# Moving one tile gather in every 27 quads from the Pool queue to row-by-row loads on the sync engine, with the edge loops of two engines unrolled

A Trainium2 kernel in raw Bass, reviewed for correctness before it was run.

## The reference

~~~python
import numpy as np
import jax
import jax.numpy as jnp
def _softmax(x, axis=-1):
    return jax.nn.softmax(x, axis=axis)
def _gelu(x):
    return jax.nn.gelu(x, approximate=True)
def _silu(x):
    return jax.nn.silu(x)
def _sigmoid(x):
    return jax.nn.sigmoid(x)
def _layernorm(x, axis=-1, eps=1e-05):
    m = jnp.mean(x, axis=axis, keepdims=True)
    v = jnp.var(x, axis=axis, keepdims=True)
    return (x - m) / jnp.sqrt(v + eps)
def _scatter_add(tgt, idx, src, axis=0):
    return tgt.at[idx].add(src)
def _segment_sum(src, seg, n):
    return jax.ops.segment_sum(src, seg, n)
kernel_name = 'mk_gnn_resnorm_d1_gnn_r8_23a17b'
def setup_inputs(seed: int=0):
    np.random.seed(seed)
    _w = jnp.asarray
    def _rec_inputs():
        import jax
        import jax.numpy as jnp
        _gk = jax.random.key(seed)
        x = -0.000202 + 1 * jax.random.normal(jax.random.fold_in(_gk, 1), (12500, 160), jnp.float32)
        src = jax.random.randint(jax.random.fold_in(_gk, 2), (400000,), 0, 12500, jnp.int32)
        dst = jax.random.randint(jax.random.fold_in(_gk, 3), (400000,), 0, 12500, jnp.int32)
        _o = jnp.argsort(dst, stable=True)
        src = src[_o]
        dst = dst[_o]
        edge_attr_4 = 0.0012443 + 1.0001 * jax.random.normal(jax.random.fold_in(_gk, 12), (400000, 4), jnp.float32)
        edge_attr_64 = 0.000127647 + 1.00004 * jax.random.normal(jax.random.fold_in(_gk, 13), (400000, 64), jnp.float32)
        node_vec1 = jax.random.uniform(jax.random.fold_in(_gk, 14), (12500, 1), jnp.float32, 0.0, 1)
        return (x, src, dst, edge_attr_4, edge_attr_64, node_vec1)
    x, src, dst, edge_attr_4, edge_attr_64, node_vec1 = _rec_inputs()
    def _L0_gnn_setup():
        import jax, jax.numpy as jnp
        import numpy as np
        N, E = (5000, 80000)
        S_IN, V_IN = (64, 32)
        S_MID, V_MID = (96, 128)
        S_OUT, V_OUT = (96, 32)
        R = 64
        FC_HID = 64
        W_NUMEL = 64 + 64 + 32 + 32 + 32
        NUM_NEIGHBORS = 16.0
        def _inv(d):
            return 1.0 / jnp.sqrt(jnp.float32(d))
        def _forward(node_features, node_attr, edge_attr, edge_scalars, lin1_ws, lin1_wv, fc_w1, fc_w2, sc_ws, sc_wv, lin2_ws, lin2_wv, edge_src, edge_dst):
            n = node_features.shape[0]
            s = node_features[:, :S_IN]
            v = node_features[:, S_IN:].reshape(n, V_IN, 3)
            a = node_attr
            sc_s = s @ sc_ws * a * _inv(S_IN)
            sc_v = jnp.einsum('nci,cd->ndi', v, sc_wv) * a[:, :, None] * _inv(V_IN)
            h_s = s @ lin1_ws * a * _inv(S_IN)
            h_v = jnp.einsum('nci,cd->ndi', v, lin1_wv) * a[:, :, None] * _inv(V_IN)
            hid = jax.nn.silu(edge_scalars @ fc_w1 * _inv(R))
            w = hid @ fc_w2 * _inv(FC_HID)
            w1, w2, w3, w4, w5 = jnp.split(w, [64, 128, 160, 192], axis=-1)
            es = h_s[edge_src]
            ev = h_v[edge_src]
            e0 = edge_attr[:, :1]
            e1 = edge_attr[:, 1:4]
            m_s1 = w1 * es * e0
            m_s2 = w4 * jnp.einsum('eci,ei->ec', ev, e1) * _inv(3)
            m_v1 = (w2 * es)[:, :, None] * e1[:, None, :]
            m_v2 = w3[:, :, None] * ev * e0[:, :, None]
            m_v3 = w5[:, :, None] * jnp.cross(ev, e1[:, None, :]) * _inv(2)
            mid_s = jnp.concatenate([m_s1, m_s2], axis=-1)
            mid_v = jnp.concatenate([m_v1, m_v2, m_v3], axis=1)
            inv_nn = 1.0 / jnp.sqrt(jnp.float32(NUM_NEIGHBORS))
            agg_s = jax.ops.segment_sum(mid_s, edge_dst, num_segments=n) * inv_nn
            agg_v = jax.ops.segment_sum(mid_v, edge_dst, num_segments=n) * inv_nn
            o_s = agg_s @ lin2_ws * a * _inv(S_MID)
            o_v = jnp.einsum('nci,cd->ndi', agg_v, lin2_wv) * a[:, :, None] * _inv(V_MID)
            pre_s = sc_s + o_s
            pre_v = sc_v + o_v
            scalars = jax.nn.silu(pre_s[:, :64])
            gates = jax.nn.sigmoid(pre_s[:, 64:96])
            gated = gates[:, :, None] * pre_v
            return jnp.concatenate([scalars, gated.reshape(n, 3 * V_OUT)], axis=-1)
        key = jax.random.key(seed)
        ks = jax.random.split(key, 13)
        return {'node_features': jax.random.normal(ks[0], (N, S_IN + 3 * V_IN), jnp.float32), 'node_attr': jnp.ones((N, 1), jnp.float32), 'edge_src': jax.random.randint(ks[1], (E,), 0, N), 'edge_dst': jax.random.randint(ks[2], (E,), 0, N), 'edge_attr': jax.random.normal(ks[3], (E, 4), jnp.float32), 'edge_scalars': jax.random.normal(ks[4], (E, R), jnp.float32), 'lin1_ws': jax.random.normal(ks[5], (S_IN, S_IN), jnp.float32), 'lin1_wv': jax.random.normal(ks[6], (V_IN, V_IN), jnp.float32), 'fc_w1': jax.random.normal(ks[7], (R, FC_HID), jnp.float32), 'fc_w2': jax.random.normal(ks[8], (FC_HID, W_NUMEL), jnp.float32), 'sc_ws': jax.random.normal(ks[9], (S_IN, S_OUT), jnp.float32), 'sc_wv': jax.random.normal(ks[10], (V_IN, V_OUT), jnp.float32), 'lin2_ws': jax.random.normal(ks[11], (S_MID, S_OUT), jnp.float32), 'lin2_wv': jax.random.normal(ks[12], (V_MID, V_OUT), jnp.float32)}
    _L0_gnn_all = _L0_gnn_setup()
    _L0_gnn_in = {k: v for k, v in _L0_gnn_all.items() if k in ('lin1_ws', 'lin1_wv', 'fc_w1', 'fc_w2', 'sc_ws', 'sc_wv', 'lin2_ws', 'lin2_wv')}
    del _L0_gnn_all
    return {'x': x, 'src': src, 'dst': dst, 'edge_attr_4': edge_attr_4, 'edge_attr_64': edge_attr_64, 'node_vec1': node_vec1, 'L0_gnn_lin1_ws': _L0_gnn_in['lin1_ws'], 'L0_gnn_lin1_wv': _L0_gnn_in['lin1_wv'], 'L0_gnn_fc_w1': _L0_gnn_in['fc_w1'], 'L0_gnn_fc_w2': _L0_gnn_in['fc_w2'], 'L0_gnn_sc_ws': _L0_gnn_in['sc_ws'], 'L0_gnn_sc_wv': _L0_gnn_in['sc_wv'], 'L0_gnn_lin2_ws': _L0_gnn_in['lin2_ws'], 'L0_gnn_lin2_wv': _L0_gnn_in['lin2_wv']}
def reference(x, src, dst, edge_attr_4, edge_attr_64, node_vec1, L0_gnn_lin1_ws, L0_gnn_lin1_wv, L0_gnn_fc_w1, L0_gnn_fc_w2, L0_gnn_sc_ws, L0_gnn_sc_wv, L0_gnn_lin2_ws, L0_gnn_lin2_wv):
    import jax
    import jax.numpy as jnp
    def _L0_gnn_ref(node_features, node_attr, edge_src, edge_dst, edge_attr, edge_scalars, lin1_ws, lin1_wv, fc_w1, fc_w2, sc_ws, sc_wv, lin2_ws, lin2_wv):
        import jax, jax.numpy as jnp
        import numpy as np
        N, E = (5000, 80000)
        S_IN, V_IN = (64, 32)
        S_MID, V_MID = (96, 128)
        S_OUT, V_OUT = (96, 32)
        R = 64
        FC_HID = 64
        W_NUMEL = 64 + 64 + 32 + 32 + 32
        NUM_NEIGHBORS = 16.0
        def _inv(d):
            return 1.0 / jnp.sqrt(jnp.float32(d))
        def _forward(node_features, node_attr, edge_attr, edge_scalars, lin1_ws, lin1_wv, fc_w1, fc_w2, sc_ws, sc_wv, lin2_ws, lin2_wv, edge_src, edge_dst):
            n = node_features.shape[0]
            s = node_features[:, :S_IN]
            v = node_features[:, S_IN:].reshape(n, V_IN, 3)
            a = node_attr
            sc_s = s @ sc_ws * a * _inv(S_IN)
            sc_v = jnp.einsum('nci,cd->ndi', v, sc_wv) * a[:, :, None] * _inv(V_IN)
            h_s = s @ lin1_ws * a * _inv(S_IN)
            h_v = jnp.einsum('nci,cd->ndi', v, lin1_wv) * a[:, :, None] * _inv(V_IN)
            hid = jax.nn.silu(edge_scalars @ fc_w1 * _inv(R))
            w = hid @ fc_w2 * _inv(FC_HID)
            w1, w2, w3, w4, w5 = jnp.split(w, [64, 128, 160, 192], axis=-1)
            es = h_s[edge_src]
            ev = h_v[edge_src]
            e0 = edge_attr[:, :1]
            e1 = edge_attr[:, 1:4]
            m_s1 = w1 * es * e0
            m_s2 = w4 * jnp.einsum('eci,ei->ec', ev, e1) * _inv(3)
            m_v1 = (w2 * es)[:, :, None] * e1[:, None, :]
            m_v2 = w3[:, :, None] * ev * e0[:, :, None]
            m_v3 = w5[:, :, None] * jnp.cross(ev, e1[:, None, :]) * _inv(2)
            mid_s = jnp.concatenate([m_s1, m_s2], axis=-1)
            mid_v = jnp.concatenate([m_v1, m_v2, m_v3], axis=1)
            inv_nn = 1.0 / jnp.sqrt(jnp.float32(NUM_NEIGHBORS))
            agg_s = jax.ops.segment_sum(mid_s, edge_dst, num_segments=n) * inv_nn
            agg_v = jax.ops.segment_sum(mid_v, edge_dst, num_segments=n) * inv_nn
            o_s = agg_s @ lin2_ws * a * _inv(S_MID)
            o_v = jnp.einsum('nci,cd->ndi', agg_v, lin2_wv) * a[:, :, None] * _inv(V_MID)
            pre_s = sc_s + o_s
            pre_v = sc_v + o_v
            scalars = jax.nn.silu(pre_s[:, :64])
            gates = jax.nn.sigmoid(pre_s[:, 64:96])
            gated = gates[:, :, None] * pre_v
            return jnp.concatenate([scalars, gated.reshape(n, 3 * V_OUT)], axis=-1)
        return _forward(node_features, node_attr, edge_attr, edge_scalars, lin1_ws, lin1_wv, fc_w1, fc_w2, sc_ws, sc_wv, lin2_ws, lin2_wv, edge_src, edge_dst)
    x = _layernorm(x + _L0_gnn_ref(x, node_vec1, src, dst, edge_attr_4, edge_attr_64, L0_gnn_lin1_ws, L0_gnn_lin1_wv, L0_gnn_fc_w1, L0_gnn_fc_w2, L0_gnn_sc_ws, L0_gnn_sc_wv, L0_gnn_lin2_ws, L0_gnn_lin2_wv), axis=-1)
    return x
_drawn_inputs = setup_inputs
def setup_inputs(seed=0):
    import zlib
    import numpy as np
    out = dict(_drawn_inputs(seed))
    spreads = {}
    factors = {}
    for name, (base, spread) in spreads.items():
        noise = np.random.default_rng([zlib.crc32(name.encode()), seed]).standard_normal(out[name].shape)
        drawn = base * np.exp(spread * noise) if base else spread * noise
        out[name] = jnp.asarray(drawn.astype(out[name].dtype))
    for name, factor in factors.items():
        out[name] = (out[name] * factor).astype(out[name].dtype)
    return out
~~~

## The kernel before

This version passed the check below.

Parts that the change does not touch are left out, as marked.

~~~python
from contextlib import ExitStack
import numpy as np
import concourse.bass as bass
from concourse import mybir
F32 = mybir.dt.float32
I32 = mybir.dt.int32
ALU = mybir.AluOpType
ACT = mybir.ActivationFunctionType
AX = mybir.AxisListType
ds = bass.ds
P = 128
N, E = 12500, 400000
S, V, HID = 64, 32, 64
F = S + 3 * V
SO = S + V
WN = 2 * S + 3 * V
PW = 14 * V
K4 = 4
AW = F
TW = AW - P
EPS = 1e-5
TILES = 3128
EP = TILES * P
QT = 4
QUADS = TILES // QT
W = 32
W8 = 8
CHECKS = 9
RING = 8
ROUNDS = QUADS // RING
REST = QUADS - ROUNDS * RING
GROUP = 2
QE = QT * P
CH = QE // 2
E4_ROUNDS = 12
E4_FIRST = E4_ROUNDS * RING * QT
E4_PIECES = 8
E4_PIECE = (TILES - E4_FIRST) // E4_PIECES
assert E4_FIRST + E4_PIECES * E4_PIECE == TILES and REST % 2 == 0
NBLK = (N + P - 1) // P
LASTN = N - (NBLK - 1) * P
CB = 4
AGG_ROWS = 99 * P
SPARE = N + W
W_ORDER = [(64, 64), (192, 32), (160, 32), (128, 32), (0, 64)]
B5X, B4Z, B2A, B5Y, B2B, B4X, B5Z, B4Y, B3X, B1A = 0, 1, 2, 3, 4, 5, 6, 8, 9, 12
PICK = [(B3X, 1), (B2A, 1), (B5X, 2), (B5X, 1)]
CHUNKS = K4 * F // P
C_W = HID ** -0.5 * 16.0 ** -0.5
C_S = C_W * SO ** -0.5
C_V = C_W * P ** -0.5
def lin2_rows():
    rows = []
    for k in range(K4):
        first, step = PICK[k]
        for j in range(5):
            block, a = first + step * j, k - 1
            if block in (B1A, B1A + 1):
                rows.append((block - B1A, None, C_S))
            elif block in (B4X, B4Y, B4Z):
                assert (B4X, B4Y, B4Z)[a] == block
                rows.append((2, None, C_S * 3 ** -0.5))
            elif block in (B2A, B2B):
                rows.append((int(block == B2B), a, C_V))
            elif block in range(B3X, B3X + 3):
                rows.append((2, block - B3X, C_V))
            else:
                c = (B5X, B5Y, B5Z).index(block)
                i = 3 - a - c
                rows.append((3, i, C_V * 2 ** -0.5 * (1 if (c - i) % 3 == 1 else -1)))
    return rows
class Shared:
    pass
def picked(prod, k):
    first, step = PICK[k]
    if step == 1:
        return prod[:, V * first:V * (first + 5)]
    return prod[:, V * first:V * (first + 5 * step)].rearrange("p (b s c) -> p b s c", s=step, c=V)[:, :, 0, :]
def setup_block(nc, io, m):
    with ExitStack() as ctx:
        def sb(name, shape, dt=F32):
            return ctx.enter_context(nc.sbuf_tensor(name, shape, dt))
        def sem(name):
            return ctx.enter_context(nc.semaphore(name))
        SLOTS = 4
# ... lines 86 to 88 left out
        arow = sb("arow", [NBLK, P])
        iot = sb("iot", [P, P], I32)
        iotf = sb("iotf", [P, P])
        iotk = sb("iotk", [P, K4], I32)
        iotp = sb("iotp", [1, 2, P], I32)
        rowp = sb("rowp", [1, 2, P])
        place = sb("place", [P, 2])
        far = sb("far", [P, K4])
        dist = sb("dist", [P, W])
        iotw = sb("iotw", [P, W], I32)
        ones = sb("ones", [P, P])
        l1v = sb("l1v", [P, V])
# ... lines 101 to 115 left out
        psh = [ctx.enter_context(nc.psum_tensor(f"psh{i}", [P, 2, 512], F32)) for i in range(2)]
        psp = ctx.enter_context(nc.psum_tensor("psp", [P, 512], F32))
        psa = ctx.enter_context(nc.psum_tensor("psa", [P, 512], F32))
        psf = ctx.enter_context(nc.psum_tensor("psf", [P, 512], F32))
# ... lines 120 to 162 left out
        def _(sp):
# ... lines 164 to 169 left out
            def load_x(c, chunk, width):
                sp.dma_start(xa[:, c, 0:width], io["xT"][0:P, ds(chunk * (CB * P), width)]).then_inc(s_xin[c], 16)
                sp.dma_start(xz[:, c, :], io["xzT"][:, ds(chunk * P, P)]).then_inc(s_xin[c], 16)
            for c in range(SLOTS):
                load_x(c, c, CB * P)
            sp.dma_start(m.dst[:], io["dstT"]).then_inc(s_dst, 16)
            sp.dma_start(tbase[:], io["tile_base"].to_broadcast([P, TILES])).then_inc(s_dst, 16)
            with sp.Fori(1, rounds) as i:
                for c in range(SLOTS):
# ... lines 179 to 183 left out
            sp.dma_start(m.e4[:, 0:E4_FIRST, :], io["e4T"][:, 0:E4_FIRST, :]).then_inc(s_edge, 16)
            sp.dma_start(m.src[:], io["srcT"]).then_inc(s_edge, 16)
            for c in range(SLOTS):
                sp.wait_ge(s_hout[c], 16 * (rounds + (2 if c == 0 else 0)))
            sp.wait_ge(s_edge, 32)
        @block.gpsimd
        def _(pool):
# ... lines 191 to 194 left out
            nc.gpsimd.iota(iotw[:], pattern=[[1, W]], base=0, channel_multiplier=0).then_inc(s_iota, 1)
            nc.gpsimd.iota(iotr[:], pattern=[[P, ROUNDS - 1]], base=P, channel_multiplier=0).then_inc(s_iota, 1)
            nc.gpsimd.iota(m.spare[:], pattern=[[1, 1]], base=SPARE, channel_multiplier=1).then_inc(s_iota, 1)
        @block.vector
# ... lines 199 to 292 left out
        def _(pe):
# ... lines 294 to 314 left out
            for c in range(SLOTS):
                chunk(c, 0, [P] * CB, 32, c >= 2)
            with pe.Fori(1, rounds) as i:
                for c in range(SLOTS):
                    chunk(c, i, [P] * CB, 32 * (i + 1), True)
# ... lines 320 to 323 left out
        def _(act):
            for dst, src in loads:
                act.dma_start(dst, src).then_inc(s_w, 16)
            act.wait_ge(s_fc, 1)
            for dst, src in late:
                act.dma_start(dst, src).then_inc(s_w, 16)
            act.wait_ge(s_a, 1)
            def chunk(c, i, first):
                if not first:
                    act.wait_ge(s_hout[c], 16 * i)
                at = SLOTS * i + c
                for b in range(CB):
                    if b % 2 == 0:
                        act.wait_ge(s_hps, CB * at + b + 2)
                        act.sem_inc(s_tick, 1)
                    nc.scalar.activation(hrow[:, c, b, :], psh[c % 2][:, b // 2, F * (b % 2):F * (b % 2) + F], ACT.Copy,
                                         scale=m.a[:, ds(at * CB + b, 1)]).then_inc(s_hcp, 1)
                act.wait_ge(s_hcp, CB * (at + 1))
                act.dma_start(m.h[ds(at * (CB * P), CB * P), :].rearrange("(b p) f -> p b f", p=P),
                              hrow[:, c, :, :]).then_inc(s_hout[c], 16)
            for c in range(SLOTS):
                chunk(c, 0, True)
            with act.Fori(1, rounds) as i:
                for c in range(SLOTS):
                    chunk(c, i, False)
            act.wait_ge(s_hout[0], 16 * rounds)
            done = CB * chunks
            for b, width in enumerate([P, LASTN]):
                act.wait_ge(s_hps, done + 2)
                nc.scalar.activation(hrow[0:width, 0, b, :], psh[0][0:width, 0, F * b:F * b + F], ACT.Copy,
                                     scale=m.a[0:width, done + b:done + b + 1]).then_inc(s_hcp, 1)
            act.wait_ge(s_hcp, done + 2)
            act.dma_start(m.h[done * P:done * P + P, :], hrow[:, 0, 0, :]).then_inc(s_hout[0], 16)
            act.dma_start(m.h[done * P + P:N, :], hrow[0:LASTN, 0, 1, :]).then_inc(s_hout[0], 16)
def edge_block(nc, io, m):
    with ExitStack() as ctx:
        def sb(name, shape, dt=F32):
            return ctx.enter_context(nc.sbuf_tensor(name, shape, dt))
        def sem(name):
            return ctx.enter_context(nc.semaphore(name))
        es = sb("es", [P, 2 * CH])
        hid = sb("hid", [P, 2 * CH])
        idx = sb("idx", [P, 1], I32)
        rows = sb("rows", [P, RING * QT, F])
        prod = sb("prod", [P, 2, QT, PW])
        hot = sb("hot", [P, 2, 2 * QT, W8])
        sel = sb("sel", [P, 2, QT, K4, W8])
        tsum = sb("tsum", [P, 2, PW])
        shifts = sb("shifts", [P, 2, 2, K4, W])
        aggsb = sb("aggsb", [P, 2, AW])
        ag = sb("nag", [P, K4 * AW])
        xr = sb("nxr", [P, F])
        xs = sb("nxs", [S, P])
        xv = sb("nxv", [3 * V, P])
        turned = sb("turned", [P, CHUNKS, P])
        act_s = sb("act_s", [P, S])
        tanh_g = sb("tanh_g", [P, V])
        vec_s = sb("vec_s", [P, 3 * V])
        gate = sb("gate", [P, V])
        y = sb("y", [P, F])
        yn = sb("yn", [P, F])
        stats = sb("stats", [P, 6])
        aggr = sb("aggr", [P, 2])
        rstd = sb("rstd", [P, 1])
        dstrow = sb("dstrow", [P, P], I32)
        same = sb("same", [P, P])
        before = sb("before", [P, P])
        nbefore = sb("nbefore", [P, 2])
        rowf = sb("rowf", [P, 2])
        row = sb("row", [P, 1], I32)
        gsel = sb("gsel", [P, K4, P])
        gsum = sb("gsum", [P, K4 * AW])
        psw = [ctx.enter_context(nc.psum_tensor(f"psw{b}", [P, QT, 256], F32)) for b in range(2)]
        psx = ctx.enter_context(nc.psum_tensor("psx", [P, 2 * CH], F32))
        pst = [ctx.enter_context(nc.psum_tensor(f"pst_e{b}", [P, 512], F32)) for b in range(2)]
        psg = ctx.enter_context(nc.psum_tensor("psg", [P, 512], F32))
        e4_loaded = sem("e4_loaded")
        es_loaded = sem("es_loaded")
        hid_summed = sem("hid_summed")
        hid_ready = sem("hid_ready")
        w_ready = sem("w_ready")
        loads_seen = sem("loads_seen")
        rows_loaded = [sem(f"rows_loaded{u}") for u in range(RING)]
        hot_ready = sem("hot_ready")
        prod_ready = sem("prod_ready")
        shifts_ready = sem("shifts_ready")
        tiles_summed = sem("tiles_summed")
        tsum_copied = sem("tsum_copied")
        quad_summed = sem("quad_summed")
        agg_copied = sem("agg_copied")
        agg_stored = [sem(f"agg_stored{b}") for b in range(2)]
        n_in = [sem(f"n_in{c}") for c in range(3)]
        n_turned = sem("n_turned")
        n_freed = sem("n_freed")
        n_lin = sem("n_lin")
        n_gate = sem("n_gate")
        n_mul = sem("n_mul")
        n_res = sem("n_res")
        n_stats = sem("n_stats")
        n_aggr = sem("n_aggr")
        n_var = sem("n_var")
        n_std = sem("n_std")
# ... lines 426 to 446 left out
        def weigh(out, w, vec, blocks, frm, axes, n):
            out = out[:, :, V * blocks[0]:V * blocks[0] + 3 * V * len(blocks)] if len(blocks) > 1 and blocks[1] - blocks[0] == 3 \
                else out[:, :, V * blocks[0]:V * blocks[0] + V * len(blocks)]
            if len(blocks) > 1 and blocks[1] - blocks[0] == 3:
                out = out.rearrange("p t (i s c) -> p t i s c", s=3, c=V)[:, :, :, 0, :]
            else:
                out = out.rearrange("p t (i c) -> p t i c", c=V)
            w_part = w[:, :, frm:frm + V].unsqueeze(2).to_broadcast([P, n, len(blocks), V])
            ev = vec[:, :, S + V * axes.start:S + V * axes.stop].rearrange("p t (i c) -> p t i c", c=V)
            return nc.vector.tensor_tensor(out, w_part, ev, ALU.mult)
        def all_products(out, w, vec, n):
            weigh(out, w, vec, (B5X, B5Y, B5Z), S, range(0, 3), n)
# ... lines 459 to 463 left out
            nc.vector.tensor_tensor(w2, w[:, :, 0:S].rearrange(halves, c=V), vec[:, :, 0:S].rearrange(halves, c=V), ALU.mult)
            return nc.vector.tensor_tensor(out[:, :, V * B1A:V * B1A + S], w[:, :, S + 3 * V:WN], vec[:, :, 0:S], ALU.mult)
        main_bufs = (ag[:], xr[:], xs[:], xv[:])
        def spare_bufs(v):
            flat = rows[:, 16 * v:16 * v + K4, :].rearrange("p k f -> p (k f)")
            return flat, rows[:, 16 * v + 4, :], rows[0:S, 16 * v + 5, 0:P], rows[0:3 * V, 16 * v + 6, 0:P]
        @block.sync
        def _(sp):
            miss = sp.value_load(m.misses[0:1, 0:1], min_val=0, max_val=CHECKS * P)
            def quad(q, i, b, free):
                at = sp.value_load(m.base[0:1, ds(q, 1)], min_val=0, max_val=N - 1)
                sp.wait_ge(agg_copied, q + 1)
                sp.sem_inc(loads_seen, 1)
                if b:
                    sp.wait_ge(agg_stored[0], 16 * (i + 1))
                elif free:
                    sp.wait_ge(agg_stored[1], 16 * i)
                sp.sem_inc(loads_seen, 1)
                sp.dma_start(m.agg[ds(at, W), :].rearrange("n (k c) -> k n c", k=K4),
                             aggsb[:, b, :]).then_inc(agg_stored[b], 16)
            def node_load(k, width, bufs, c, free):
                if free:
                    sp.wait_ge(n_res, k)
                sp.sem_inc(loads_seen, 1)
                nodes, r = ds(k * P, width), slice(0, width)
                sp.dma_start(bufs[0][r, :], m.agg[nodes, :]).then_inc(n_in[c], 16)
                sp.dma_start(bufs[1][r, :], io["x"][nodes, :]).then_inc(n_in[c], 16)
                sp.dma_start(bufs[2][:, r], io["xT"][0:S, nodes]).then_inc(n_in[c], 16)
                sp.dma_start(bufs[3][:, r], io["xT"][S:F, nodes]).then_inc(n_in[c], 16)
            def node_store(k, width):
                sp.wait_ge(n_norm, k + 1)
                sp.sem_inc(loads_seen, 1)
                sp.dma_start(io["out"][ds(k * P, width), :], yn[0:width, :]).then_inc(n_out, 16)
            def round_of(R, quads, first, loading, storing):
                for u in range(quads):
                    quad(R * RING + u, R * (RING // 2) + u // 2, u % 2, not first or u >= 2)
                    if loading and u == 1:
                        node_load(R - 2, P, main_bufs, 0, storing)
                    if storing and u == RING - 1:
                        node_store(R - 3, P)
            with sp.If(miss == 0):
                round_of(0, RING, True, False, False)
                round_of(1, RING, False, False, False)
                round_of(2, RING, False, True, False)
                with sp.Fori(3, ROUNDS) as R:
                    round_of(R, RING, False, True, True)
                round_of(ROUNDS, REST, False, True, True)
                for b in range(2):
                    sp.wait_ge(agg_stored[b], 16 * (QUADS // 2))
                node_load(NBLK - 2, P, spare_bufs(0), 1, False)
                node_load(NBLK - 1, LASTN, spare_bufs(1), 2, False)
                for k in range(ROUNDS - 3, NBLK):
                    node_store(k, P if k < NBLK - 1 else LASTN)
                sp.wait_ge(n_out, 16 * NBLK)
            with sp.Else():
                sp.wait_ge(g_zero, 1)
                with sp.Fori(0, AGG_ROWS // P) as b:
                    sp.dma_start(m.agg[ds(b * P, P), :], gsum[:]).then_inc(g_cleared, 16)
                sp.wait_ge(g_cleared, 16 * (AGG_ROWS // P))
                def tile(q, u, first):
                    if not first:
                        sp.wait_ge(g_added, 16 * (QT * q + u))
                        sp.sem_inc(loads_seen, 1)
                    h = S * (u % 2)
                    sp.dma_start(es[0:S, 0:P], io["esP"][h:h + S, ds(q * CH + P * (u // 2), P)]).then_inc(g_es, 16)
                    sp.dma_start(dstrow[:], io["dst"][ds(QT * q + u, 1), :].to_broadcast([P, P])).then_inc(g_dst, 16)
                for u in range(QT):
                    tile(0, u, u == 0)
                with sp.Fori(1, QUADS) as q:
                    for u in range(QT):
                        tile(q, u, False)
                sp.wait_ge(g_added, 16 * TILES)
                node_load(0, P, main_bufs, 0, False)
                with sp.Fori(1, NBLK - 1) as k:
                    node_store(k - 1, P)
                    node_load(k, P, main_bufs, 0, True)
                node_store(NBLK - 2, P)
                node_load(NBLK - 1, LASTN, main_bufs, 0, True)
                node_store(NBLK - 1, LASTN)
                sp.wait_ge(n_out, 16 * NBLK)
        @block.gpsimd
        def _(pool):
            miss = pool.value_load(m.misses[0:1, 0:1], min_val=0, max_val=CHECKS * P)
            def gather(q, j, summed):
                u = q % RING
                if summed:
                    pool.wait_ge(tiles_summed, summed)
                t = q * QT + j
                nc.gpsimd.indirect_dma_start(
                    out=rows[:, u * QT + j, :], out_offset=None, in_=m.h,
                    in_offset=bass.IndirectOffsetOnAxis(ap=m.src[:, t:t + 1], axis=0)).then_inc(rows_loaded[u], 16)
            with pool.If(miss == 0):
                for q in range(QUADS):
                    for j in range(QT):
                        gather(q, j, max(0, q - 2) if j == 0 and q % GROUP == 0 and q >= GROUP else 0)
            with pool.Else():
                with pool.Fori(0, TILES) as t:
                    pool.wait_ge(g_idx, t + 1)
                    pool.sem_inc(g_seen, 1)
                    nc.gpsimd.indirect_dma_start(
                        out=rows[:, 0, :], out_offset=None, in_=m.h,
                        in_offset=bass.IndirectOffsetOnAxis(ap=idx[:, 0:1], axis=0)).then_inc(g_rows, 16)
                    pool.wait_ge(g_copy, t + 1)
                    pool.sem_inc(g_seen, 1)
                    nc.gpsimd.indirect_dma_start(
                        out=m.agg, out_offset=bass.IndirectOffsetOnAxis(ap=row[:, 0:1], axis=0),
                        in_=gsum[:], in_offset=None, compute_op=ALU.add).then_inc(g_added, 16)
        @block.scalar
        def _(act):
            miss = act.value_load(m.misses[0:1, 0:1], min_val=0, max_val=CHECKS * P)
            def load(r):
                act.dma_start(es[:], io["esP"][:, ds(r * (2 * CH), 2 * CH)]).then_inc(es_loaded, 16)
            def activate(r, free, following):
                act.wait_ge(hid_summed, r + 1)
# ... lines 578 to 580 left out
                if following:
                    load(r + 1)
            def copy_out(q, i, b, free):
                act.wait_ge(quad_summed, q + 1)
# ... lines 585 to 593 left out
            def node_copy(k, width):
                act.wait_ge(n_turned, 2 * k + 1)
                src = psx[:, 0:4 * P].rearrange("p (c n) -> p c n", c=4)[:, :, 0:width]
                nc.scalar.activation(turned[:, 0:4, 0:width], src, ACT.Copy).then_inc(n_freed, 1)
            def node_copy_last(k, width):
                act.wait_ge(n_turned, 2 * k + 2)
                nc.scalar.activation(turned[:, 4, 0:width], psx[:, 0:width], ACT.Copy).then_inc(n_freed, 1)
            def node_gates(k, width):
                r, col = slice(0, width), ds(k, 1)
                act.wait_ge(n_lin, k + 1)
                act.sem_inc(n_tick, 1)
# ... lines 605 to 627 left out
            with act.If(miss == 0):
# ... lines 629 to 635 left out
                round_of(2, RING, False, True, False)
                with act.Fori(3, ROUNDS) as R:
                    round_of(R, RING, False, True, True)
                round_of(ROUNDS, REST, False, True, True)
                copy_out(QUADS - 1, QUADS // 2 - 1, 1, True)
                node_copy_last(ROUNDS - 2, P)
                node_gates(ROUNDS - 2, P)
                node_std(ROUNDS - 3, P)
                node_std(ROUNDS - 2, P)
                for k in (NBLK - 2, NBLK - 1):
                    width = P if k < NBLK - 1 else LASTN
                    node_copy(k, width)
                    node_copy_last(k, width)
                    node_gates(k, width)
                    node_std(k, width)
            with act.Else():
                for q in range(E4_PIECES):
                    tiles = slice(E4_FIRST + q * E4_PIECE, E4_FIRST + (q + 1) * E4_PIECE)
                    act.dma_start(m.e4[:, tiles, :], io["e4T"][:, tiles, :]).then_inc(e4_loaded, 16)
                with act.Fori(0, TILES) as t:
                    act.wait_ge(g_hid, t + 1)
                    nc.scalar.activation(hid[0:S, 0:P], psx[0:S, 0:P], ACT.Silu,
                                         scale=HID ** -0.5).then_inc(g_act, 1)
                    act.wait_ge(g_sum, t + 1)
                    for h, bank in enumerate(pst):
                        ins = nc.scalar.activation(gsum[:, 2 * AW * h:2 * AW * h + 2 * AW], bank[:, 0:2 * AW], ACT.Copy)
                    ins.then_inc(g_copy, 1)
                def node_all(k, width):
# ... lines 664 to 666 left out
                    node_std(k, width)
                with act.Fori(0, NBLK - 1) as k:
                    node_all(k, P)
                node_all(NBLK - 1, LASTN)
        @block.vector
        def _(dve):
            miss = dve.value_load(m.misses[0:1, 0:1], min_val=0, max_val=CHECKS * P)
            def window_hits(I, u):
                tiles = ds((I * RING + u) * QT, 2 * QT)
                nc.vector.tensor_tensor(
                    hot[:, u // 2 % 2, :, :], m.win[:, 0:W8].unsqueeze(1).to_broadcast([P, 2 * QT, W8]),
                    m.local[:, tiles].unsqueeze(2).to_broadcast([P, 2 * QT, W8]), ALU.is_equal).then_inc(hot_ready, 1)
            def products(I, u, first):
                q = I * RING + u
                b = u % 2
                if not first:
                    dve.wait_ge(tiles_summed, q - 1)
                if b == 0:
                    window_hits(I, u)
                if b == 0:
                    dve.wait_ge(hot_ready, RING // 2 * I + u // 2 + 1)
                nc.vector.tensor_tensor(
                    sel[:, b, :, :, :], hot[:, u // 2 % 2, QT * b:QT * b + QT, :].unsqueeze(2).to_broadcast([P, QT, K4, W8]),
                    m.e4[:, ds(q * QT, QT), :].unsqueeze(3).to_broadcast([P, QT, K4, W8]), ALU.mult)
                dve.wait_ge(w_ready, q + 1)
                dve.wait_ge(rows_loaded[u], 16 * QT * (I + 1))
                vec = rows[:, QT * u:QT * u + QT, :]
                all_products(prod[:, b, :, :], psw[b], vec, QT).then_inc(prod_ready, 1)
                if not first:
                    dve.wait_ge(quad_summed, q - 1)
                nc.vector.tensor_tensor(
                    shifts[:, b, :, :, :].rearrange("p h k n -> p h (k n)"),
                    m.shift[:].rearrange("p k n -> p (k n)").unsqueeze(1).to_broadcast([P, 2, P]),
                    m.off[:, ds(q, 1), :].rearrange("p o h -> p (o h)").unsqueeze(2).to_broadcast([P, 2, P]),
                    ALU.is_equal).then_inc(shifts_ready, 1)
            def node_residual(k, width, x_rows, following):
                r = slice(0, width)
                vec = y[r, S:F].rearrange("p (d i) -> p d i", i=3)
                dve.wait_ge(n_freed, 3 * k + 3)
                if following:
                    dve.wait_ge(n_norm, k)
                nc.vector.tensor_scalar(gate[r, :], tanh_g[r, :], 0.5, 0.5, ALU.mult, ALU.add).then_inc(n_gate, 1)
                nc.vector.tensor_tensor(y[r, 0:S], act_s[r, :], x_rows[r, 0:S], ALU.add)
                dve.wait_ge(n_gate, k + 1)
# ... lines 711 to 738 left out
                node_variance(k, width)
                node_normalise(k, width, stored)
            def round_of(R, quads, first, finishing, stored):
                for u in range(quads):
                    products(R, u, first and u < 2)
                    if finishing and u == 2:
                        node_residual(R - 3, P, xr, stored)
                    if finishing and u == 3:
                        node_stats(R - 3, P)
                    if finishing and u == 4:
                        node_moments(R - 3, P)
                    if finishing and u == 5:
                        node_variance(R - 3, P)
                    if finishing and u == 7:
                        node_normalise(R - 3, P, stored)
            with dve.If(miss == 0):
                nc.vector.memset(prod[:, :, :, V * 7:V * 8], 0.0)
                round_of(0, RING, True, False, False)
                with dve.Fori(1, 3) as I:
                    round_of(I, RING, False, False, False)
                round_of(3, RING, False, True, False)
                with dve.Fori(4, E4_ROUNDS) as I:
                    round_of(I, RING, False, True, True)
                dve.wait_ge(e4_loaded, 16 * E4_PIECES)
                with dve.Fori(E4_ROUNDS, ROUNDS) as I:
                    round_of(I, RING, False, True, True)
                round_of(ROUNDS, REST, False, True, True)
                node_normalise(ROUNDS - 3, P, True)
                node_all(ROUNDS - 2, P, xr, True)
                node_all(NBLK - 2, P, spare_bufs(0)[1], True)
                node_all(NBLK - 1, LASTN, spare_bufs(1)[1], True)
            with dve.Else():
                nc.vector.memset(gsum[:], 0.0).then_inc(g_zero, 1)
                dve.wait_ge(e4_loaded, 16 * E4_PIECES)
                STEPS = 6
                with dve.Fori(0, TILES) as t:
                    step = [0]
                    def then(ins):
                        ins.then_inc(g_step, 1)
                        step[0] += 1
                        dve.wait_ge(g_step, t * STEPS + step[0])
                    dve.wait_ge(g_es, 16 * (t + 1))
                    dve.wait_ge(g_dst, 16 * (t + 1))
                    nc.vector.tensor_tensor(same[:], dstrow[:], m.dst[:, ds(t, 1)].to_broadcast([P, P]), ALU.is_equal).then_inc(g_step, 1)
                    step[0] += 1
                    nc.vector.tensor_copy(idx[:, 0:1], m.src[:, ds(t, 1)]).then_inc(g_idx, 1)
                    dve.wait_ge(g_step, t * STEPS + step[0])
                    then(nc.vector.tensor_tensor(before[:], same[:], m.earlier[:], ALU.mult))
                    then(nc.vector.tensor_reduce(nbefore[:, 0:1], before[:], AX.X, ALU.max))
                    then(nc.vector.tensor_tensor(rowf[:, 0:1], m.spare[:], m.dst[:, ds(t, 1)], ALU.subtract))
                    then(nc.vector.tensor_tensor(rowf[:, 1:2], rowf[:, 0:1], nbefore[:, 0:1], ALU.mult))
                    then(nc.vector.tensor_tensor(row[:], rowf[:, 1:2], m.dst[:, ds(t, 1)], ALU.add))
                    for k in range(K4):
                        nc.vector.tensor_tensor(gsel[:, k, :], same[:], m.e4[:, ds(t, 1), k].to_broadcast([P, P]), ALU.mult)
                    dve.wait_ge(g_w, t + 1)
                    dve.wait_ge(g_rows, 16 * (t + 1))
                    one, w, vec = prod[:, 0, 0:1, :], psw[0][:, 0:1, :], rows[:, 0:1, :]
                    all_products(one, w, vec, 1).then_inc(g_prod, 1)
                node_all(0, P, xr, False)
                with dve.Fori(1, NBLK - 1) as k:
                    node_all(k, P, xr, True)
                node_all(NBLK - 1, LASTN, xr, True)
        @block.tensor
        def _(pe):
            miss = pe.value_load(m.misses[0:1, 0:1], min_val=0, max_val=CHECKS * P)
            def hidden(r):
                pe.wait_ge(es_loaded, 16 * (r + 1))
                nc.tensor.matmul(psx[:], m.fc1[:], es[:], start=True, stop=True).then_inc(hid_summed, 1)
            def weights(r, b):
                if b == 0:
                    pe.wait_ge(hid_ready, r + 1)
                for c in range(2):
                    both = psw[b][:, 2 * c:2 * c + 2, :].rearrange("p t w -> p (t w)")
                    at = CH * b + P * c
                    ins = nc.tensor.matmul(both[:, 0:256 + WN], hid[:, at:at + P], m.fc2[:], start=True, stop=True)
                ins.then_inc(w_ready, 1)
            def sum_tiles(q, b):
                pe.wait_ge(prod_ready, q + 1)
                for j in range(QT):
                    ins = nc.tensor.matmul(pst[b][W * j:W * j + W, 0:PW], sel[:, b, j, :, :], prod[:, b, j, :],
# ... lines 819 to 846 left out
            def round_of(R, quads, first, turning, gating):
                rest = quads < RING
                for u in range(quads):
# ... lines 850 to 852 left out
                    if b == 0 and not (rest and u == quads - 2):
                        if gating and u in (0, 2):
                            pe.wait_ge(n_freed, 3 * R - (6 if u else 7))
                        if turning and u == 6:
                            pe.wait_ge(n_freed, 3 * R - 5)
# ... lines 858 to 885 left out
            with pe.Else():
                with pe.Fori(0, QUADS) as q:
                    for u in range(QT):
# ... lines 889 to 894 left out
                        for k in range(K4):
                            at = AW * (k % 2)
                            ins = nc.tensor.matmul(pst[k // 2][:, at:at + AW], gsel[:, k, :], picked(prod[:, 0, 0, :], k),
                                                   start=True, stop=True, skip_group_check=True)
                        ins.then_inc(g_sum, 1)
# ... lines 900 to 905 left out
                node_all(0, P, False)
                with pe.Fori(1, NBLK - 1) as k:
                    node_all(k, P, True)
                node_all(NBLK - 1, LASTN, True)
def build(nc, io):
    with ExitStack() as ctx:
        def sb(name, shape, dt=F32):
            return ctx.enter_context(nc.sbuf_tensor(name, shape, dt))
        m = Shared()
        m.h = nc.dram_tensor("h_table", (N, F), F32).ap()
        m.agg = nc.dram_tensor("agg_table", (AGG_ROWS, K4 * AW), F32).ap()
        m.src = sb("src_cols", [P, TILES], I32)
        m.dst = sb("dst_cols", [P, TILES], I32)
        m.local = sb("dst_in_window", [P, TILES])
        m.e4 = sb("e4_cols", [P, TILES, K4])
        m.base = sb("window_base", [1, QUADS], I32)
        m.off = sb("tile_offset", [P, QUADS, 2])
        m.misses = sb("misses", [1, 1], I32)
        m.a = sb("a_cols", [P, NBLK])
        m.ahalf = sb("a_half", [P, NBLK])
# ... lines 926 to 928 left out
        m.shift = sb("shift", [P, K4, W])
        m.spare = sb("spare", [P, 1], I32)
        m.fc1 = sb("fc1", [P, P])
        m.fc2 = sb("fc2", [P, 256 + WN])
        m.mscs = sb("mscs", [S, SO])
        m.mscv = sb("mscv", [3 * V, 3 * V])
        m.w5 = sb("w5", [P, CHUNKS, 2 * SO])
        setup_block(nc, io, m)
        edge_block(nc, io, m)
def kernel(x, src, dst, edge_attr_4, edge_attr_64, node_vec1, L0_gnn_lin1_ws, L0_gnn_lin1_wv, L0_gnn_fc_w1,
           L0_gnn_fc_w2, L0_gnn_sc_ws, L0_gnn_sc_wv, L0_gnn_lin2_ws, L0_gnn_lin2_wv):
    import concourse.bacc as bacc
    from concourse.bass_utils import run_bass_kernel_spmd
    x, src, dst = np.asarray(x), np.asarray(src), np.asarray(dst)
    e4, es = np.asarray(edge_attr_4), np.asarray(edge_attr_64)
    def padded(x, row):
        return np.concatenate([x, np.repeat(row, EP - E, axis=0)])
    src, dst = padded(src, src[-1:]), padded(dst, dst[-1:])
    e4, es = padded(e4, np.zeros_like(e4[:1])), padded(es, np.zeros_like(es[:1]))
    xT = np.concatenate([x[:, :S].T, x[:, S:].reshape(N, V, 3).transpose(2, 1, 0).reshape(3 * V, N)])
    chunks = -(-NBLK // CB)
    xz = np.concatenate([xT[P:F], np.zeros((V, chunks * CB * P - N), xT.dtype)], axis=1)
    arrays = {
        "x": x, "xT": xT, "xzT": xz.reshape(V, chunks, CB, P).transpose(2, 0, 1, 3).reshape(CB * V, chunks * P),
        "srcT": src.reshape(TILES, P).T, "dstT": dst.reshape(TILES, P).T, "dst": dst.reshape(TILES, P),
        "tile_base": dst.reshape(TILES, P)[:, 0:1].T,
        "e4T": e4.reshape(TILES, P, K4).transpose(1, 0, 2),
        "esP": es.reshape(QUADS, 2, 2, P, S).transpose(2, 4, 0, 1, 3).reshape(2 * S, QUADS * CH),
        "node_vec": node_vec1, "lin1_ws": L0_gnn_lin1_ws, "lin1_wv": L0_gnn_lin1_wv, "fc_w1": L0_gnn_fc_w1,
        "fc_w2": L0_gnn_fc_w2, "sc_ws": L0_gnn_sc_ws, "sc_wv": L0_gnn_sc_wv, "lin2_ws": L0_gnn_lin2_ws,
        "lin2_wv": L0_gnn_lin2_wv,
    }
    nc = bacc.Bacc("TRN2", target_bir_lowering=False, num_devices=1)
    io, launch = {}, {}
    for name, a in arrays.items():
        a = np.ascontiguousarray(a)
        launch[f"in_{name}"] = a
        io[name] = nc.dram_tensor(f"in_{name}", a.shape, mybir.dt.from_np(a.dtype), kind="ExternalInput").ap()
    io["out"] = nc.dram_tensor("out", (N, F), F32, kind="ExternalOutput").ap()
    build(nc, io)
    return run_bass_kernel_spmd(nc, [launch], core_ids=[0]).results[0]["out"]
~~~

## The change

The Pool engine's indirect gathers pace the edge phase, so the sync engine takes over one tile of 128 rows in every 27 quads. It loads the source indices into registers sixteen at a time and issues five single-row DMAs per quad into a double-buffered `fetched` tile. It then copies the finished tile into its ring slot five quads before it is needed. Index rows are prefetched one fetch ahead, and the vector engine waits on a reduced gather count plus `fetch_placed`. The sync and vector loops become Python loops so that each quad's number is known at build time.

~~~diff
--- before.py
+++ after.py
@@ -45,8 +45,18 @@
 W_ORDER = [(64, 64), (192, 32), (160, 32), (128, 32), (0, 64)]
 B5X, B4Z, B2A, B5Y, B2B, B4X, B5Z, B4Y, B3X, B1A = 0, 1, 2, 3, 4, 5, 6, 8, 9, 12
 PICK = [(B3X, 1), (B2A, 1), (B5X, 2), (B5X, 1)]
 CHUNKS = K4 * F // P
+ROWS_A_TURN = 5
+LOADED = 16
+FETCH_TURNS = -(-P // ROWS_A_TURN)
+FETCH_EVERY = FETCH_TURNS + 1
+FETCH_FIRST = 2 * RING
+FETCH_AHEAD = 5
+FETCHED = {q: n for n, q in enumerate(range(FETCH_FIRST + FETCH_TURNS + FETCH_AHEAD, QUADS - RING, FETCH_EVERY))}
+FETCH_TILE = QT - 1
+def gathers_before(q):
+    return sum(QT - (p in FETCHED) for p in range(q % RING, q + 1, RING))
 C_W = HID ** -0.5 * 16.0 ** -0.5
 C_S = C_W * SO ** -0.5
 C_V = C_W * P ** -0.5
 def lin2_rows():
@@ -364,8 +374,10 @@
         es = sb("es", [P, 2 * CH])
         hid = sb("hid", [P, 2 * CH])
         idx = sb("idx", [P, 1], I32)
         rows = sb("rows", [P, RING * QT, F])
+        picks = sb("picks", [1, 2, P], I32)
+        fetched = sb("fetched", [P, 2, F])
         prod = sb("prod", [P, 2, QT, PW])
         hot = sb("hot", [P, 2, 2 * QT, W8])
         sel = sb("sel", [P, 2, QT, K4, W8])
         tsum = sb("tsum", [P, 2, PW])
@@ -403,8 +415,11 @@
         hid_ready = sem("hid_ready")
         w_ready = sem("w_ready")
         loads_seen = sem("loads_seen")
         rows_loaded = [sem(f"rows_loaded{u}") for u in range(RING)]
+        picks_loaded = sem("picks_loaded")
+        rows_fetched = [sem(f"rows_fetched{b}") for b in range(2)]
+        fetch_placed = sem("fetch_placed")
         hot_ready = sem("hot_ready")
         prod_ready = sem("prod_ready")
         shifts_ready = sem("shifts_ready")
         tiles_summed = sem("tiles_summed")
@@ -480,8 +495,39 @@
                     sp.wait_ge(agg_stored[1], 16 * i)
                 sp.sem_inc(loads_seen, 1)
                 sp.dma_start(m.agg[ds(at, W), :].rearrange("n (k c) -> k n c", k=K4),
                              aggsb[:, b, :]).then_inc(agg_stored[b], 16)
+            pick = [sp.alloc_register(f"pick{i}") for i in range(LOADED)]
+            def fetch_turn(turn):
+                n, part = divmod(turn - FETCH_FIRST, FETCH_EVERY)
+                if turn < FETCH_FIRST or n >= len(FETCHED):
+                    return
+                b = n % 2
+                quad_of = FETCH_FIRST + FETCH_TURNS + FETCH_AHEAD + n * FETCH_EVERY
+                if part == 0:
+                    if n >= 2:
+                        sp.wait_ge(fetch_placed, 16 * (n - 1))
+                    t = quad_of * QT + FETCH_TILE
+                    if n == 0:
+                        sp.dma_start(picks[:, b, :], io["src"][t:t + 1, :]).then_inc(picks_loaded, 16)
+                    if n + 1 < len(FETCHED):
+                        t += FETCH_EVERY * QT
+                        sp.dma_start(picks[:, 1 - b, :], io["src"][t:t + 1, :]).then_inc(picks_loaded, 16)
+                    if n == 0:
+                        sp.wait_ge(picks_loaded, 32)
+                    else:
+                        sp.wait_ge(picks_loaded, 16 * (n + 1))
+                if part < FETCH_TURNS:
+                    for p in range(part * ROWS_A_TURN, min(P, (part + 1) * ROWS_A_TURN)):
+                        if p % LOADED == 0:
+                            sp.load(pick, picks[:, b, p:p + LOADED])
+                        at = sp.snap(pick[p % LOADED], min_val=0, max_val=N - 1)
+                        sp.dma_start(fetched[p:p + 1, b, :], m.h[ds(at, 1), :]).then_inc(rows_fetched[b], 16)
+                else:
+                    u = quad_of % RING
+                    sp.wait_ge(rows_fetched[b], 16 * P * (n // 2 + 1))
+                    sp.wait_ge(prod_ready, quad_of - RING + 1)
+                    sp.dma_start(rows[:, u * QT + FETCH_TILE, :], fetched[:, b, :]).then_inc(fetch_placed, 16)
             def node_load(k, width, bufs, c, free):
                 if free:
                     sp.wait_ge(n_res, k)
                 sp.sem_inc(loads_seen, 1)
@@ -496,17 +542,18 @@
                 sp.dma_start(io["out"][ds(k * P, width), :], yn[0:width, :]).then_inc(n_out, 16)
             def round_of(R, quads, first, loading, storing):
                 for u in range(quads):
                     quad(R * RING + u, R * (RING // 2) + u // 2, u % 2, not first or u >= 2)
+                    fetch_turn(R * RING + u)
                     if loading and u == 1:
                         node_load(R - 2, P, main_bufs, 0, storing)
                     if storing and u == RING - 1:
                         node_store(R - 3, P)
             with sp.If(miss == 0):
                 round_of(0, RING, True, False, False)
                 round_of(1, RING, False, False, False)
                 round_of(2, RING, False, True, False)
-                with sp.Fori(3, ROUNDS) as R:
+                for R in range(3, ROUNDS):
                     round_of(R, RING, False, True, True)
                 round_of(ROUNDS, REST, False, True, True)
                 for b in range(2):
                     sp.wait_ge(agg_stored[b], 16 * (QUADS // 2))
@@ -554,8 +601,10 @@
                     in_offset=bass.IndirectOffsetOnAxis(ap=m.src[:, t:t + 1], axis=0)).then_inc(rows_loaded[u], 16)
             with pool.If(miss == 0):
                 for q in range(QUADS):
                     for j in range(QT):
+                        if q in FETCHED and j == FETCH_TILE:
+                            continue
                         gather(q, j, max(0, q - 2) if j == 0 and q % GROUP == 0 and q >= GROUP else 0)
             with pool.Else():
                 with pool.Fori(0, TILES) as t:
                     pool.wait_ge(g_idx, t + 1)
@@ -688,9 +737,11 @@
                 nc.vector.tensor_tensor(
                     sel[:, b, :, :, :], hot[:, u // 2 % 2, QT * b:QT * b + QT, :].unsqueeze(2).to_broadcast([P, QT, K4, W8]),
                     m.e4[:, ds(q * QT, QT), :].unsqueeze(3).to_broadcast([P, QT, K4, W8]), ALU.mult)
                 dve.wait_ge(w_ready, q + 1)
-                dve.wait_ge(rows_loaded[u], 16 * QT * (I + 1))
+                dve.wait_ge(rows_loaded[u], 16 * gathers_before(q))
+                if q in FETCHED:
+                    dve.wait_ge(fetch_placed, 16 * (FETCHED[q] + 1))
                 vec = rows[:, QT * u:QT * u + QT, :]
                 all_products(prod[:, b, :, :], psw[b], vec, QT).then_inc(prod_ready, 1)
                 if not first:
                     dve.wait_ge(quad_summed, q - 1)
@@ -753,15 +804,15 @@
                         node_normalise(R - 3, P, stored)
             with dve.If(miss == 0):
                 nc.vector.memset(prod[:, :, :, V * 7:V * 8], 0.0)
                 round_of(0, RING, True, False, False)
-                with dve.Fori(1, 3) as I:
+                for I in range(1, 3):
                     round_of(I, RING, False, False, False)
                 round_of(3, RING, False, True, False)
-                with dve.Fori(4, E4_ROUNDS) as I:
+                for I in range(4, E4_ROUNDS):
                     round_of(I, RING, False, True, True)
                 dve.wait_ge(e4_loaded, 16 * E4_PIECES)
-                with dve.Fori(E4_ROUNDS, ROUNDS) as I:
+                for I in range(E4_ROUNDS, ROUNDS):
                     round_of(I, RING, False, True, True)
                 round_of(ROUNDS, REST, False, True, True)
                 node_normalise(ROUNDS - 3, P, True)
                 node_all(ROUNDS - 2, P, xr, True)
@@ -949,9 +1000,9 @@
     chunks = -(-NBLK // CB)
     xz = np.concatenate([xT[P:F], np.zeros((V, chunks * CB * P - N), xT.dtype)], axis=1)
     arrays = {
         "x": x, "xT": xT, "xzT": xz.reshape(V, chunks, CB, P).transpose(2, 0, 1, 3).reshape(CB * V, chunks * P),
-        "srcT": src.reshape(TILES, P).T, "dstT": dst.reshape(TILES, P).T, "dst": dst.reshape(TILES, P),
+        "srcT": src.reshape(TILES, P).T, "dstT": dst.reshape(TILES, P).T, "dst": dst.reshape(TILES, P), "src": src.reshape(TILES, P),
         "tile_base": dst.reshape(TILES, P)[:, 0:1].T,
         "e4T": e4.reshape(TILES, P, K4).transpose(1, 0, 2),
         "esP": es.reshape(QUADS, 2, 2, P, S).transpose(2, 4, 0, 1, 3).reshape(2 * S, QUADS * CH),
         "node_vec": node_vec1, "lin1_ws": L0_gnn_lin1_ws, "lin1_wv": L0_gnn_lin1_wv, "fc_w1": L0_gnn_fc_w1,
~~~

## The check

The check is the build for the chip, then a run in the instruction-level simulator with its race detector on. The run must end, and the outputs must be finite and agree with the reference within bounds. The ways it can end:

A. it passes
B. a data race: two accesses to the same memory (SBUF, PSUM or DRAM) that nothing orders, a PSUM bank conflict among them
C. a semaphore race: a wait that different increments can meet, or an increment or clear that is not ordered with a wait and can change what the wait sees
D. deadlock or hang: instructions wait on each other for ever, whether the build finds the cycle, the simulator stops, or the run times out
E. NaN or inf turns up in an output or on the way
F. wrong values: finite, but they differ from the reference by more than the check allows
G. a read of memory that was never written or still holds another tile's data, or an access out of bounds
H. the build refuses the kernel: no space, an operand or instruction that the hardware rules do not allow, or a check of the builder such as low-precision accumulation
I. the chip stops the program with an error

## The review, before the run

**Schedule.** `QUADS` is 782 and `FETCH_TURNS` is 26. `FETCHED` is 47, 74, …, 749, which is 27 entries. Fetch n runs over turns 16+27n to 41+27n and is placed at turn 42+27n for quad 47+27n. The last placement is at turn 744. Rows 0 to 127 are all covered, since 26 turns of 5 are clipped by `min(P, …)`. The register group reloads at p = 0, 16, …, 112.

**Gather counts.** Pool skips only `j == FETCH_TILE`, so the `tiles_summed` wait on `j == 0` survives. `gathers_before(q)` subtracts the skipped tile for the same slot. The index is always a Python int after the unrolling. Safe.

**Ring slot reuse.** The placement writes `rows[:, u * QT + 3, :]` after `sp.wait_ge(prod_ready, quad_of - RING + 1)`, so the products of quad_of−8 have read it. The next gather into the slot waits on `tiles_summed`, which follows the vector read. Safe.

**`fetched` reuse.** Fetch n waits for `fetch_placed >= 16 * (n - 1)`, so placement n−2 has been read out. Placement n−1 may be in flight at that point. The vector engine observed placement n−2 at quad 27n−7, and the sync engine learned of that through `agg_copied` before issuing n−1. The wait has only one meaning.

**`rows_fetched[b]`.** There is one semaphore per buffer. The wait is for the total of all 128 DMAs, and n+2 is issued only after it. The peak is 14·2048 = 28672, below the 50048 that `g_added` already uses. Safe.

**Vector wait on `fetch_placed`.** Placement n+1 is issued at turn 69+27n, after quad 47+27n has been consumed. Safe.

**Deadlock.** Placement needs `agg_copied` for quad 42+27n. The vector engine can run through quad 46+27n without it. No cycle found.

**`picks_loaded`.** This deserves the least trust. One semaphore serves both halves of `picks`, and each fetch issues the next prefetch before it waits for its own row:
- n=0 issues loads 0 and 1 and waits for 32, the full total. This is sound.
- n=1 issues load 2 and waits for 32. That value was already observed, so this is sound.
- n=2 issues load 3 and then runs `sp.wait_ge(picks_loaded, 16 * (n + 1))`, which is 48. Loads 0 and 1 account for 32. Load 2, issued at turn 43, has never been waited on by any engine. Load 3 has just been issued. The remaining 16 can come from either load, or from a mixture.

The same holds for n=3 to 25. At n=26 nothing new is issued, so the wait is for the total.

The Trainium skill's page on DMA bandwidth and descriptors says that one engine's DMAs do not complete in FIFO order. It also says that two in-flight DMAs sharing a semaphore let a wait pass early, and asks for one semaphore per in-flight slot. Load 2 has 27 turns in which to land, so the simulated values would probably be right. Elapsed time is not an ordering, however. A happens-before detector should object to the wait for 48 at turn 70. The old code splits `s_xin`, `s_hout`, `agg_stored` and `rows_loaded` by slot. Splitting `picks_loaded` by `b`, or waiting before the prefetch, would close the hole.

**`picks` overwrite.** Load n+1 overwrites the half that `sp.load` read during fetch n−1. Both are on the sync engine in program order. Small risk.

**Build.** `picks` and `fetched` add about 2.3 KiB per partition to roughly 170 KiB, so they fit. The 3456 `snap` values plus 16 held registers depend on register allocation reusing dead values.

**Numerics.** The rows come unchanged from `m.h` with the same indices, so values do not change.

Chances: A 0.17, B 0.04, C 0.69, D 0.02, E 0.01, F 0.01, G 0.01, H 0.04, I 0.01.

Forecast: C

## The result

The version failed with a semaphore race.

~~~text
SemaphoreRace: SP (I-3866) waits for semaphore $142 picks_loaded >= 48, which can be met by SP (I-2441) (incremented it to 48) and also by SP (I-3864) (incremented it to 64): on hardware the wait may pass after either.
~~~

## The repair

A later version passed the same check. Against the failing version:

~~~diff
--- before.py
+++ after.py
@@ -410,19 +410,19 @@
         pst = [ctx.enter_context(nc.psum_tensor(f"pst_e{b}", [P, 512], F32)) for b in range(2)]
         psg = ctx.enter_context(nc.psum_tensor("psg", [P, 512], F32))
         e4_loaded = sem("e4_loaded")
         es_loaded = sem("es_loaded")
         hid_summed = sem("hid_summed")
         hid_ready = sem("hid_ready")
         w_ready = sem("w_ready")
         loads_seen = sem("loads_seen")
         rows_loaded = [sem(f"rows_loaded{u}") for u in range(RING)]
-        picks_loaded = sem("picks_loaded")
+        picks_loaded = [sem(f"picks_loaded{b}") for b in range(2)]
         rows_fetched = [sem(f"rows_fetched{b}") for b in range(2)]
         fetch_placed = sem("fetch_placed")
         hot_ready = sem("hot_ready")
         prod_ready = sem("prod_ready")
         shifts_ready = sem("shifts_ready")
         tiles_summed = sem("tiles_summed")
         tsum_copied = sem("tsum_copied")
         quad_summed = sem("quad_summed")
         agg_copied = sem("agg_copied")
@@ -502,26 +502,23 @@
                 if turn < FETCH_FIRST or n >= len(FETCHED):
                     return
                 b = n % 2
                 quad_of = FETCH_FIRST + FETCH_TURNS + FETCH_AHEAD + n * FETCH_EVERY
                 if part == 0:
                     if n >= 2:
                         sp.wait_ge(fetch_placed, 16 * (n - 1))
                     t = quad_of * QT + FETCH_TILE
                     if n == 0:
-                        sp.dma_start(picks[:, b, :], io["src"][t:t + 1, :]).then_inc(picks_loaded, 16)
+                        sp.dma_start(picks[:, b, :], io["src"][t:t + 1, :]).then_inc(picks_loaded[b], 16)
                     if n + 1 < len(FETCHED):
                         t += FETCH_EVERY * QT
-                        sp.dma_start(picks[:, 1 - b, :], io["src"][t:t + 1, :]).then_inc(picks_loaded, 16)
-                    if n == 0:
-                        sp.wait_ge(picks_loaded, 32)
-                    else:
-                        sp.wait_ge(picks_loaded, 16 * (n + 1))
+                        sp.dma_start(picks[:, 1 - b, :], io["src"][t:t + 1, :]).then_inc(picks_loaded[1 - b], 16)
+                    sp.wait_ge(picks_loaded[b], 16 * (n // 2 + 1))
                 if part < FETCH_TURNS:
                     for p in range(part * ROWS_A_TURN, min(P, (part + 1) * ROWS_A_TURN)):
                         if p % LOADED == 0:
                             sp.load(pick, picks[:, b, p:p + LOADED])
                         at = sp.snap(pick[p % LOADED], min_val=0, max_val=N - 1)
                         sp.dma_start(fetched[p:p + 1, b, :], m.h[ds(at, 1), :]).then_inc(rows_fetched[b], 16)
                 else:
                     u = quad_of % RING
                     sp.wait_ge(rows_fetched[b], 16 * P * (n // 2 + 1))
~~~

## Why

The fault is one semaphore, `picks_loaded`, counting loads into both halves of `picks` while each fetch but the last starts the next load before it waits for its own.

These lines of part 0 cause it. The prefetch comes first:

`sp.dma_start(picks[:, 1 - b, :], io["src"][t:t + 1, :]).then_inc(picks_loaded, 16)`

The wait for the fetch's own row comes after it:

`sp.wait_ge(picks_loaded, 16 * (n + 1))`

Call the row used by fetch n load n. The counts run as follows:

- **n = 0** issues load 0 and load 1 and waits for 32. Exactly 32 have been issued, so both must have landed.
- **n = 1** issues load 2, which brings the issued total to 48, and waits for 32. The sync engine has already seen 32, so this wait adds nothing and is harmless. No engine has waited for load 2 yet.
- **n = 2** issues load 3, which brings the total to 64, and waits for 48. Loads 0 and 1 are known to have given 32. For the detector the missing 16 may come from load 2 or from load 3.

The tool's message describes this case. The only wait for 48 is the one at n = 2. The increment to 48 is the third load on the semaphore, issued at n = 1, and the increment to 64 is the fourth, issued just before the wait. Both come from SP, and being issued by one engine does not order their completion.

The same arithmetic holds for n = 3 to 25. At n = 26 nothing more is prefetched, so the wait is for the total. The tool printed only one pair.

The repair makes `picks_loaded` a list of two, one per half. Load n now increments `picks_loaded[n % 2]`. The prefetch inside fetch n goes to `picks_loaded[1 - b]`, so it cannot help the wait on `picks_loaded[b]`.

The new wait is `sp.wait_ge(picks_loaded[b], 16 * (n // 2 + 1))`. When it runs, exactly `n // 2 + 1` loads have been issued on that semaphore. For b = 0 they are loads 0, 2, …, n, and for b = 1 they are loads 1, 3, …, n. The threshold is therefore the total issued, and it can only be met when all of them have landed. Load n + 2, the next on the same semaphore, is issued in fetch n + 1, after this wait in the sync engine's program order.

This cures the fault, because the wait now means that the row about to be read is in place. The special case for n = 0 goes away because the general formula gives 16 there. Load 1 is then awaited at n = 1, a wait that had been idle before.

No line of the repair is unrelated to the fault. The gather counts, `fetch_placed`, `rows_fetched`, the registers and the unrolled loops are unchanged, and the later version passed with them. Waiting for the fetch's own row before issuing the prefetch should also work from n = 2 on; that is not run.

In the tool's order load 2 brings the count to 48 and load 3 to 64, so the message does not show this wait passing early in the simulated run; the evidence does not settle whether the values would have been right without the detector.

## On a chip

The pattern could do harm: the Trainium skill's DMA page says that one issuing engine's DMAs need not complete in order, and that two in flight on one semaphore let a wait pass early, with stale data seen on trn2. Here, before the wait of fetch n, the sync engine has already waited on `rows_fetched` for all the row DMAs of fetch n − 1, which it issued after load n. By the code the older load also has 27 quads in which to land, so stale indices are unlikely here; no chip run is shown.

## The review in hindsight

The review was right, and its count at n=2 decided the forecast: "Load 2, issued at turn 43, has never been waited on by any engine. Load 3 has just been issued. The remaining 16 can come from either load, or from a mixture." The tool named the same wait for 48 and the same two increments.

Two further steps kept the finding precise. It cleared n=1 because 32 had already been observed, and the tool's complaint was indeed about the wait for 48. It also refused to take the long gap as an order: "Elapsed time is not an ordering". The first fix it offered, splitting by `b`, is the repair that passed. Its doubts about `snap` registers and the `picks` overwrite came to nothing, since the later version passed with both unchanged.

## What to carry to other kernels

When a double-buffered load is prefetched, list for each wait how many increments may have been issued on that semaphore by then. If the threshold is below that total and has not already been observed, a later DMA that was issued before its engine knew the intended one to be complete can meet the wait in place of the intended one, even when one engine issued both. Give each buffer half its own semaphore, and check that every wait is for all that can have been issued on it by then, unless its count has already been observed. The first trips may be sound, as n = 0 and n = 1 were here, so count until the pattern is steady.
